# A change to a kernel

A Trainium2 kernel in raw Bass. Each change is traced through the code before it is run; then its result is given, and at the end why.

## The inputs

From the reference program:

~~~python
kernel_name = 'mk_prb_d2_jaxref_r8_7fa0b8'
~~~

The reference program's inputs, by name, type and shape:

~~~text
L0_attn_x: float32 [8, 512, 128]
L0_attn_Wk: float32 [128, 128]
L0_attn_Wq: float32 [128, 128]
L0_attn_Wv: float32 [128, 128]
L0_attn_Wo: float32 [128, 128]
L0_attn_bo: float32 [128]
L0_attn_kln_w: float32 [8]
L0_attn_kln_b: float32 [8]
L0_attn_qln_w: float32 [8]
L0_attn_qln_b: float32 [8]
L0_ffn_norm_gamma: float32 [128]
L0_ffn_slot_norm_gamma: float32 [128]
L0_ffn_slot_embeds: float32 [8, 64, 128]
L0_ffn_w1: float32 [8, 128, 512]
L0_ffn_b1: float32 [8, 512]
L0_ffn_w2: float32 [8, 512, 128]
L0_ffn_b2: float32 [8, 128]
L1_attn_w_q12: float32 [128, 256]
L1_attn_w_k12: float32 [128, 256]
L1_attn_w_v: float32 [128, 128]
L1_attn_lambda_q1: float32 [128]
L1_attn_lambda_k1: float32 [128]
L1_attn_lambda_q2: float32 [128]
L1_attn_lambda_k2: float32 [128]
L1_ffn_ln1_weight: float32 [128]
L1_ffn_ln1_bias: float32 [128]
L1_ffn_ln2_weight: float32 [128]
L1_ffn_ln2_bias: float32 [128]
L1_ffn_qkv_weight: float32 [256, 128]
L1_ffn_proj_weight: float32 [128, 128]
L1_ffn_router_weight: float32 [128, 8]
L1_ffn_moe_w1: float32 [8, 128, 512]
L1_ffn_moe_w2: float32 [8, 512, 128]
~~~

## The kernel

This version passes the check below. Parts that the changes do not touch are left out, as marked.

~~~python
from contextlib import ExitStack
import concourse.bass as bass
from concourse import mybir
ALU = mybir.AluOpType
ACT = mybir.ActivationFunctionType
F32 = mybir.dt.float32
F32R = mybir.dt.float32r
BF16 = mybir.dt.bfloat16
I32 = mybir.dt.int32
X = mybir.AxisListType.X
P = 128
B, T, D = 8, 512, 128
NT = T // P
TILES = B * NT
H, HD = 16, 8
ES, EXP, SLOTS = 512, 8, 64
HID = 512
NJ = HID // P
# ... lines 19 to 22 left out
CHUNK = 8
PAIRS = TILES // 2
A_TURN_BANKS = (0, 1, 6, 7)
RW = D + 2
CAP = 1280
class Chain:
    def __init__(self, eng, sem):
        self.eng, self.sem, self.start, self.n, self.it, self.per = eng, sem, 0, 0, 0, 0
    def loop(self, it, per):
        self.start, self.n, self.it, self.per = self.start + self.n, 0, it, per
    def end_loop(self, times):
        assert self.n == self.per, (self.n, self.per)
        self.start, self.n, self.it, self.per = self.start + times * self.per, 0, 0, 0
    def link(self, ins):
        self.n += 1
        ins.then_inc(self.sem, 1)
        self.eng.wait_ge(self.sem, self.it * self.per + (self.start + self.n))
def at(half, par, per, n):
    return half * (2 * per) + (par * per + n)
G = 4
NG = H // G
# ... lines 44 to 46 left out
QL = 64
class Rounds:
    def __init__(self, times, ahead, period, length, streams):
        items, self.early, self.period = [], set(), period
        for time, item in times:
# ... lines 52 to 55 left out
        self.order = [item for _, item in sorted(items)]
# ... lines 57 to 62 left out
    def passed(self, stream, it, ahead, kind, g, i):
        item = (kind, g % self.period, i)
        length = len(self.streams[stream])
        back = ahead + g // self.period - (item in self.early)
        n = self.streams[stream].index(item) + 1 if back else self.place(stream, it, item)
        return it * length + ((2 + back) * length + n)
    def place_before(self, stream, item, step, first, last=False):
# ... lines 70 to 82 left out
class Skip:
    def __init__(self, rounds, eng, sem, stream, times=1):
        self.eng, self.sem, self.names, self.times = eng, sem, rounds.streams[stream], times
        self.early = rounds.early
        self.past(-len(self.names))
    def past(self, given):
        n = given
        while n < len(self.names) and (n < 0 or self.names[n] not in self.early):
            n += 1
        if n > given:
            if given > 0:
                self.eng.wait_ge(self.sem, self.times * (len(self.names) + given))
            self.eng.sem_inc(self.sem, self.times * (n - given))
    def after(self, item):
        self.past(self.names.index(item) + 1)
# ... lines 98 to 106 left out
        for kind, times in OF_GROUP.items():
# ... lines 108 to 113 left out
        for kind, times in OF_BATCH.items():
            for n, time in enumerate(times):
                yield 8 * NG * b + time, (kind, b, n)
B_ROUNDS = Rounds(item_times(), AHEAD, PG, 8 * PG, {
# ... lines 118 to 122 left out
EARLY = B_ROUNDS.early
def pair_of_banks(unit):
    return B_ROUNDS.streams["unit"].index(unit) % 3
def c_item_times():
    for b in range(2):
# ... lines 128 to 130 left out
        for u in range(8):
            yield t0 + u, ("l", b, u)
            if u >= 4:
                yield t0 + u + 1.8, ("c", b, u)
# ... lines 135 to 141 stand in the diff
LAMBDA_INIT = 0.8
DSCALE = float(D) ** -0.25
SEEN = ((0, 3, 4, 7), (1, 2, 5, 6))
# ... lines 145 to 157 left out
        for m, early in enumerate((6.7, 5.3, 4.0, 3.3)):
# ... lines 159 to 201 left out
        self.order = [item for _, item in sorted(times)]
# ... lines 203 to 214 left out
        for c, (turn, hidden, output) in enumerate(((-2.5, 0, 2), (-1.5, 1, 4), (-0.8, 3, 5))):
# ... lines 216 to 218 left out
G_ROUNDS = Rounds(g_item_times(), 0, 2, 12, {
    "t": lambda x: x[0] == "t", "h": lambda x: x[0] == "h", "y": lambda x: x[0] == "y"})
def build(nc, x_in, wqkv_in, wo_in, bo_in, qlnw_in, qlnb_in, klnw_in, klnb_in, gam_in, sgam_in, slots_in,
          w1_in, b1_in, w2_in, b2_in, wq12_in, wk12_in, wv_in, lams_in,
          lnc_in, wqkv1_in, wproj_in, wr_in, mw1_in, mw2_in, out):
    ctx = ExitStack()
    with ctx:
        def sb(name, shape, dt=F32, at=None):
            return (at or ctx).enter_context(nc.sbuf_tensor(name, shape, dt))
        def sem(name):
            return ctx.enter_context(nc.semaphore(name))
        pair01 = [ctx.enter_context(nc.psum_tensor(f"banks{i}", [P, 2, 512], F32)) for i in range(4)]
        bank = [pair01[i // 2][:, i % 2, :] for i in range(8)]
# ... lines 232 to 242 left out
        turns = sem("turns")
# ... lines 244 to 253 left out
        memA = ctx.enter_context(ExitStack())
        wqkv = sb("wqkv", [P, 3 * D], at=memA)
        wcen = sb("wcen", [P, 3 * D], at=memA)
        wsum = sb("wsum", [P, 2 * H], at=memA)
        centre = sb("centre", [P, P], at=memA)
        xTA = sb("xTA", [P, 4, 2 * P], at=memA)
        sqA = sb("sqA", [P, 4, 2 * D], at=memA)
# ... lines 261 to 263 left out
        A_qp, A_qs = sem("A_qkv_in_psum"), sem("A_qkv_in_sbuf")
        A_sq, A_ss = sem("A_squares_ready"), sem("A_squares_summed")
        A_sd = sem("A_deviation_ready")
# ... lines 267 to 294 stand in the diff
        C_xf = sem("C_xf_sd")
        C_xg = sem("C_xg_ready")
# ... lines 297 to 303 stand in the diff
        C_pp, C_ps = sem("C_pair_psum"), sem("C_pair_sbuf")
        C_st, C_op, C_os = [sem("C_staged_even"), sem("C_staged_odd")], sem("C_out_psum"), sem("C_out_sbuf")
        C_crs = sem("C_sums_inverted")
        memC.close()
        memA.close()
        memB = ctx.enter_context(ExitStack())
        Bm = lambda name, shape, dt=F32: sb("B_" + name, shape, dt, at=memB)
# ... lines 311 to 388 left out
        xs = Fm("xs", [P, B, 2, NT, RW])
        xfs = Fm("xfs", [P, 2, T])
        rl, ra, rb, oh1, oh2 = (Fm(n, [P, 2, 2 * NT, EXP]) for n in ("rl", "ra", "rb", "oh1", "oh2"))
# ... lines 392 to 406 left out
        xh, xl = Fm("xh", [P, 2, CAP], F32R), Fm("xl", [P, 2, CAP], F32R)
        w1h, w1l = Fm("w1h", [P, 2, HID], F32R), Fm("w1l", [P, 2, HID], F32R)
# ... lines 409 to 427 left out
        block = ctx.enter_context(nc.Block())
        @block.sync
        def _(sp):
            for c in range(4):
                sp.dma_start(x[:, 8 * c:8 * c + 8, :], x_in[8 * c * P:(8 * c + 8) * P, :].rearrange(
                    "(i p) d -> p i d", p=P)).then_inc(s_x[c], 16)
            sp.dma_start(wo[:], wo_in).then_inc(s_w, 16)
# ... lines 435 to 455 stand in the diff
            with sp.Fori(0, B // 2) as hb:
                for par in range(2):
                    sp.wait_ge(C_op, at(hb, par, NT, NT))
                    sp.dma_start(cst[:, par, :, :].rearrange("p m n -> p (m n)"),
                                 comb_dram[bass.ds(hb * 2 + par, 1)].squeeze(0)).then_inc(C_st[par], 16)
            sp.wait_ge(B_const, 1)
            def spread_keys(it, first, last=False):
                skips = [Skip(B_ROUNDS, sp, B_kp[g], f"K{g}", 32) for g in range(NG)] if first else None
                for item in B_ROUNDS.streams["misc"]:
                    kind, g, _ = item
                    if kind != "K" or (first and item not in EARLY) or (last and item in EARLY):
                        continue
                    sp.wait_ge(B_me, B_ROUNDS.passed("misc", it, item in EARLY, kind, g, 0))
# ... lines 469 to 479 left out
            sp.sem_inc(B_end, 1)
# ... lines 481 to 510 left out
            sp.sem_inc(G_zf, 2)
            with sp.Fori(1, EXP // 2) as pr:
                for par in range(2):
                    sp.wait_ge(G_tp, G_ROUNDS.passed("t", pr - 1, False, "t", par, 2))
                    sp.wait_ge(G_id, at(pr, par, 1, 0) - 1)
                    load_rows(pr, par)
                    sp.wait_ge(G_yp, G_ROUNDS.passed("y", pr - 1, False, "y", par, 2))
                    load_weights(pr, par)
                    sp.wait_ge(G_zs[par], pr * (16 * CT))
                    sp.sem_inc(G_zf, 1)
            sp.wait_ge(G_x[0], 16 * (EXP // 2))
            sp.sem_inc(G_x[0], 16)
            sp.wait_ge(G_w[0], 32 * (EXP // 2))
            sp.sem_inc(G_w[0], 32)
# ... lines 525 to 535 left out
        def _(pool):
# ... lines 537 to 543 left out
            g.affine_select(out=centre[:], in_=centre[:], compare_op=ALU.not_equal, fill=1.0 - 1.0 / D, base=0,
                            pattern=[[-1, P]], channel_multiplier=1).then_inc(s_const, 1)
            for n in range(TILES):
                pool.wait_ge(A_qs, n + 1)
# ... lines 548 to 554 stand in the diff
            own.link(g.tensor_copy(identb[:], ident[:]))
            own.link(g.memset(mask_q[:], 0.0))
            own.link(g.affine_select(out=mask_q[:], in_=mask_q[:], compare_op=ALU.is_ge, fill=NEG, base=0,
                                     pattern=[[-1, P]], channel_multiplier=1))
# ... lines 559 to 572 left out
            def pool_round(it, first, last=False):
                skips = Skip(B_ROUNDS, pool, B_md, "m") if first else None
                def masked(item):
                    _, g_, kt = item
                    pool.wait_ge(B_ex, B_ROUNDS.passed("k", it, item in EARLY, "k", g_, 2 * kt + 1))
                    pool.sem_inc(turns, 1)
# ... lines 579 to 581 left out
                def normed(item, n, padded, ready):
                    _, b, step = item
                    ahead = item in EARLY
                    i0 = (it + ahead) * (2 * NT) + b * NT
                    dst = padded[:, b].rearrange("p t (h s) -> p (t h) s", s=QL)
                    if step == 0:
                        pool.wait_ge(B_mf, B_ROUNDS.passed("misc", it, ahead, "KZ"[1 - n], NG * b + NG - 1 - PG, 0))
                        pool.sem_inc(turns, 1)
                        if n == 0:
                            g.memset(dst[:, :, MAX_AT:MAX_AT + 2], 0.0)
                        src = qkv[:, bass.ds(i0, NT), n * D:(n + 1) * D].rearrange("p t (h c) -> p t h c", c=HD)
# ... lines 593 to 595 left out
                    elif step < 3:
                        pool.sem_inc(turns, 1)
# ... lines 598 to 612 left out
                for item in B_ROUNDS.order:
                    kind, b, n = item
                    ahead = item in EARLY
# ... lines 616 to 725 left out
            for e in range(EXP):
                pr, par = divmod(e, 2)
# ... lines 728 to 747 left out
        def _(dve):
# ... lines 749 to 785 left out
            for c in range(4):
                mine = slice(CHUNK * c, CHUNK * c + CHUNK)
# ... lines 788 to 794 left out
                v.tensor_copy(sd[:, mine], st[:, mine, 1]).then_inc(s_var, 1)
# ... lines 796 to 800 left out
                v.reciprocal(rstd[:, mine], sd[:, mine]).then_inc(A_rs, 1)
                while n < CHUNK * c - 4:
                    summed(n)
                    n += 1
            dve.wait_ge(A_rs, 4)
            token_factors()
# ... lines 807 to 812 stand in the diff
                for item in C_ROUNDS.order:
                    kind, b, u = item
                    ahead = item in C_ROUNDS.early
                    if first and not ahead:
                        continue
                    def wait(sem_, stream, *what):
                        dve.wait_ge(sem_, C_ROUNDS.passed(stream, it, ahead, *what))
                    if kind == "g":
                        wait(C_sp, "s", "s", b - 2, 0)
                        i0 = (it + ahead) * (2 * NT) + b * NT
                        for t in range(NT):
                            ins = v.tensor_scalar(xc[:, t, :], x[:, bass.ds(i0 + t, 1), :].squeeze(1),
# ... lines 825 to 828 left out
                        dve.sem_inc(C_xg, 1)
                    elif kind == "l":
                        wait(C_lg, "l", "l", b, u)
                        v.tensor_reduce(nmax[:, u % 4:u % 4 + 1], bank[2 + u % 4][:], X, ALU.max, negate=True
                                        ).then_inc(C_mx, 1)
                    elif kind == "c":
                        wait(C_ex, "l", "l", b, u)
# ... lines 836 to 838 left out
                    elif kind == "u" and u >= 4:
                        wait(C_tp, "turn", "u", b, u)
                        if u == 4:
                            wait(C_sp, "s", "s", b - 1, 0)
                        v.tensor_copy(disp[:, :, (u - 4) * P:(u - 3) * P],
                                      bank[C_TURN_BANKS[C_ROUNDS.streams["turn"].index(item) % 3]][:].rearrange(
                                          "p (t n) -> p t n", t=NT)).then_inc(C_td, 1)
                    if first and kind in skips and not (kind == "u" and u < 4):
                        skips[kind].after(item)
            dve_round_c(-1, True)
            with dve.Fori(0, B // 2) as it:
                own.loop(it, 2 * (2 + 4))
                dve_round_c(it, False)
            own.end_loop(B // 2)
            dve.wait_ge(A_sd, 1)
            dve.wait_ge(C_ex, 16 * (B // 2 + 2))
# ... lines 855 to 869 stand in the diff
                    for t in range(NT):
                        i = hb * (2 * NT) + (par * NT + t)
                        xi = x[:, bass.ds(i, 1), :].squeeze(1)
                        dve.wait_ge(C_op, at(hb, par, NT, t + 1) + 2 * NT)
                        v.scalar_tensor_tensor(out=xi, in0=bank[t][:, 0:D], scalar=crs[:, bass.ds(i, 1)], in1=xi,
                                               op0=ALU.mult, op1=ALU.add).then_inc(C_os, 1)
            def dve_round(it, first, last=False):
                skips = {"q": Skip(B_ROUNDS, dve, B_mx, "q"), "rows": Skip(B_ROUNDS, dve, B_m, "rows")} if first else None
                def max_q(item):
                    _, g, i = item
                    qt, hp = divmod(i, 2)
                    dve.wait_ge(B_s1, B_ROUNDS.passed("q", it, item in EARLY, "q", g, i))
                    v.tensor_reduce(mneg[:, g % 2, qt, 2 * hp:2 * hp + 2], banks2[pair_of_banks(item)][:, :, 0:(qt + 1) * P],
                                    X, ALU.max, negate=True).then_inc(B_mx, 1)
                def max_rows(item):
                    _, g, i = item
                    dve.wait_ge(B_mx, B_ROUNDS.passed("q", it, item in EARLY, "q", g, i))
                    rows = qs[:, g // NG, :, :].rearrange("p t (h s) -> p t h s", s=QL)[:, :, G * (g % NG):G * (g % NG) + G, :]
                    own.link(v.tensor_copy(rows[:, :, :, MAX_AT], mneg[:, g % 2, :, :]))
                    v.tensor_tensor(rows[:, :, :, MAX_AT + 1], mneg[:, g % 2, :, :], rows[:, :, :, MAX_AT],
                                    ALU.subtract).then_inc(B_m, 1)
                def normalise(g):
                    dve.wait_ge(B_mf, B_ROUNDS.passed("misc", it, False, "O", g, 0))
                    o = bank[6][:].rearrange("p (t h s) -> p t h s", t=NT, h=G)
                    own.link(v.reciprocal(orc[:], o[:, :, :, HD]))
                    if g % NG == 0:
                        dve.wait_ge(B_mf, B_ROUNDS.passed("misc", it, False, "A", g - 1, 0))
# ... lines 897 to 900 left out
                    dve.sem_inc(B_me, 1)
                def residual(g):
                    dve.wait_ge(B_mf, B_ROUNDS.passed("misc", it, False, "W", g, 0))
                    dve.wait_ge(B_bo, at(it, g // NG, 1, 1))
                    xb = x[:, bass.ds(it * (2 * NT) + (g // NG) * NT, NT), :].rearrange("p t d -> p (t d)")
                    own.link(v.tensor_tensor(xb, bank[6][:], xb, ALU.add))
                    dve.sem_inc(B_me, 1)
# ... lines 908 to 911 left out
                    dve.sem_inc(turns, 1)
# ... lines 913 to 1124 left out
            def dve_round_g(it, first):
                skips = {"t": Skip(G_ROUNDS, dve, G_ts, "t"), "y": Skip(G_ROUNDS, dve, G_ys, "y")} if first else None
                for item in G_ROUNDS.order:
# ... lines 1128 to 1130 left out
                    ahead = item in G_ROUNDS.early
                    n0, n = CHUNKS[c]
                    if kind == "t":
# ... lines 1134 to 1143 left out
                        cols = slice(n0 * P, (n0 + n) * P)
# ... lines 1145 to 1163 left out
            for b in range(B):
# ... lines 1165 to 1167 left out
                v.tensor_tensor(xb, xb, xs[:, b, 1, :, 0:D], ALU.add).then_inc(G_xr, 1)
        @block.scalar
        def _(act):
# ... lines 1171 to 1173 left out
            act.dma_start(gam[:], gam_in.partition_broadcast(P)).then_inc(C_in, 16)
            act.dma_start(sgam[:], sgam_in.partition_broadcast(P)).then_inc(C_in, 16)
            act.dma_start(se[:], slots_in.rearrange("(i p) d -> p i d", p=P)).then_inc(C_in, 16)
            act.wait_ge(s_const, 2)
            def turned(pair):
                act.wait_ge(A_xTp, pair + 1)
                if pair >= 4:
                    act.wait_ge(A_qp, 2 * (pair - 4) + 2)
                a.copy(xTA[:, pair % 4, :], bank[A_TURN_BANKS[pair % 4]][:, 0:2 * P]).then_inc(A_xTs, 1)
            def deviations(c):
                mine = slice(CHUNK * c, CHUNK * c + CHUNK)
                act.wait_ge(s_var, c + 1)
                a.activation(sd[:, mine], sd[:, mine], ACT.Sqrt, bias=eps[:, 0:1]).then_inc(s_sd, 1)
# ... lines 1187 to 1194 left out
            a.copy(wcen[:], bank[5][:, 0:3 * D]).then_inc(A_ws, 1)
            deviations(0)
            for n in range(TILES):
# ... lines 1198 to 1201 left out
                    deviations(n // CHUNK + 1)
                if n == 14:
                    act.wait_ge(C_ss, 1)
# ... lines 1205 to 1211 stand in the diff
                act.sem_inc(C_cw[par], 16)
            def act_round_c(it, first):
                skips = {"l": Skip(C_ROUNDS, act, C_ex, "l"), "s": Skip(C_ROUNDS, act, C_ss2, "s"),
                         "ta": Skip(C_ROUNDS, act, C_ta, "ta")} if first else None
                for item in C_ROUNDS.order:
                    kind, b, u = item
                    ahead = item in C_ROUNDS.early
                    if kind in "gc" or (kind == "u" and u >= 4) or (first and not ahead):
                        continue
                    def wait(sem_, stream, *what):
                        act.wait_ge(sem_, C_ROUNDS.passed(stream, it, ahead, *what))
                    if kind in "xu":
# ... lines 1224 to 1229 stand in the diff
                                act.wait_ge(C_cw[b], it * 16 + 16 * (1 + ahead))
                            a.copy(comb[:, b, :, u * P:(u + 1) * P], src.rearrange("p (m n) -> p m n", m=4)
                                   ).then_inc(C_ta, 1)
                    elif kind == "l":
                        wait(C_mx, "l", "l", b, u)
                        wait(C_tp, "turn", "u", b - (u < 4), (u - 4) % 8)
                        acc = csum[:, bass.ds((it + ahead) * (2 * NT) + b * NT + u, 1)] if u < 4 else esum[:, u % 4:u % 4 + 1]
                        a.activation(ec[:, u % 4, :], bank[2 + u % 4][:], ACT.Exp, bias=nmax[:, u % 4:u % 4 + 1],
# ... lines 1238 to 1263 stand in the diff
                skips = {n: Skip(B_ROUNDS, act, s_, n) for n, s_ in (("k", B_ex), ("ot", B_ot), ("misc", B_me))} if first else None
                def turned(item, dst):
                    kind, g, _ = item
                    act.wait_ge(B_mf, B_ROUNDS.passed("misc", it, item in EARLY, kind, g, 0))
                    if kind == "K":
                        act.wait_ge(B_kp[(g - 2) % NG], 32 * B_ROUNDS.passed(f"K{(g - 2) % NG}", it, item in EARLY, "K", g - 2, 0))
                    a.copy(dst, bank[6][:] if kind == "A" else bank[6][:].bitcast(BF16)).then_inc(B_me, 1)
                def expo(item):
                    _, g, i = item
                    kt, hp = divmod(i, 2)
                    act.wait_ge(B_s2, B_ROUNDS.passed("k", it, item in EARLY, "k", g, i))
                    act.wait_ge(B_pv, B_ROUNDS.passed("pv", it, item in EARLY, "pv", g - 1, kt))
# ... lines 1276 to 1278 left out
                def out_T(item):
                    _, g, kt = item
                    act.wait_ge(B_pv, B_ROUNDS.passed("pv", it, item in EARLY, "pv", g, kt))
                    a.copy(ot[:, g % 2, :], bank[7][:]).then_inc(B_ot, 1)
# ... lines 1283 to 1304 left out
            act.sem_inc(B_end, 1)
# ... lines 1306 to 1311 left out
            def turned(item):
                kind, a_, m = item
                n = D_PLAN.nth("misc", *item)
                src = misc_bank(n)
# ... lines 1316 to 1397 left out
            def act_round_g(it, first):
# ... lines 1399 to 1401 left out
                for item in G_ROUNDS.order:
# ... lines 1403 to 1406 left out
                    act.wait_ge(G_yp, G_ROUNDS.passed("y", it, False, "y", (3 * e + c - 2) // 3, (c - 2) % 3))
                    for m in range(NJ):
                        act.wait_ge(G_hp, NJ * G_ROUNDS.passed("h", it, False, "h", e, c) - (NJ - 1 - m))
                        a.activation(gh[:, (3 * e + c) % 2, m, 0:n], bank[m][:, 0:n], ACT.Gelu).then_inc(G_hs, 1)
# ... lines 1411 to 1419 left out
        def _(pe):
            t_ = nc.tensor
            pe.wait_ge(s_const, 2)
            def turn(pair):
                if pair % (CHUNK // 2) == 0:
                    pe.wait_ge(s_x[pair // (CHUNK // 2)], 16)
                if pair >= 4:
                    pe.wait_ge(A_xTs, pair - 3)
# ... lines 1428 to 1434 left out
            t_.matmul(bank[5][:, 0:3 * D], centre[:], wqkv[:], start=True, stop=True).then_inc(A_wp, 1)
            turn(2)
            pe.wait_ge(A_ws, 1)
            for n in range(TILES):
                if n % 2 == 0 and n // 2 + 3 < PAIRS:
                    turn(n // 2 + 3)
# ... lines 1441 to 1443 left out
                t_.matmul(bank[2 + n % 4][:, 0:3 * D], xTA[:, n // 2 % 4, n % 2 * P:(n % 2 + 1) * P], wcen[:], start=True,
                          stop=True).then_inc(A_qp, 1)
            pe.wait_ge(C_sn, 1)
            pe.wait_ge(A_xTs, PAIRS)
# ... lines 1448 to 1454 stand in the diff
                         "s": Skip(C_ROUNDS, pe, C_sp, "s")} if first else None
                for item in C_ROUNDS.order:
                    kind, b, u = item
                    ahead = item in C_ROUNDS.early
                    if kind in "gc" or (first and not ahead):
                        continue
                    def wait(sem_, stream, *what):
                        pe.wait_ge(sem_, C_ROUNDS.passed(stream, it, ahead, *what))
                    if kind in "xu":
                        before, earlier = C_ROUNDS.place_before("turn", item, 3, first)
                        if before:
                            by_act = before in C_ROUNDS.streams["ta"]
                            pe.wait_ge(C_ta if by_act else C_td,
                                       C_ROUNDS.value("ta" if by_act else "td", it, before, earlier))
                        if kind == "x":
                            wait(C_xg, "g", "g", b, 0)
                            blocks = [xg[:, b, t, :] for t in range(NT)]
                        else:
                            if u < 4:
                                wait(C_ex, "l", "l", b, u)
                            else:
                                wait(C_sc, "c", "c", b, u)
                            blocks = [ec[:, u % 4, m * P:(m + 1) * P] for m in range(4)]
                        dst = bank[C_TURN_BANKS[C_ROUNDS.streams["turn"].index(item) % 3]]
                        for n, blk in enumerate(blocks):
                            ins = t_.transpose(dst[:, n * P:(n + 1) * P], blk, ident[:])
                        ins.then_inc(C_tp, 1)
                    elif kind == "l":
                        before, earlier = C_ROUNDS.place_before("l", item, 4, first)
# ... lines 1484 to 1493 stand in the diff
                        for t in range(NT):
                            ins = t_.matmul(bank[6][:], xg[:, b, t, :], disp[:, t, :], start=(t == 0), stop=(t == NT - 1))
                        ins.then_inc(C_sp, 1)
                    if first:
                        skips["turn" if kind in "xu" else kind].after(item)
            pe_round_c(-1, True)
            with pe.Fori(0, B // 2) as it:
                pe_round_c(it, False)
# ... lines 1502 to 1533 stand in the diff
                for par in range(2):
                    pe.wait_ge(C_st[par], hb * 16 + 16)
                    for t in range(NT):
                        pe.wait_ge(C_os, at(hb, par, NT, t + 1))
                        for m in range(4):
                            ins = t_.matmul(bank[t][:, 0:D], cst[:, par, m, t * P:(t + 1) * P],
                                            eo[:, bass.ds(hb * 2 + par, 1), m, :].squeeze(1), start=(m == 0),
                                            stop=(m == 3))
                        ins.then_inc(C_op, 1)
            def pe_round(it, first, last=False):
# ... lines 1544 to 1551 left out
                def scores_q(item):
# ... lines 1553 to 1555 left out
                    if i == 0:
                        pe.wait_ge(B_me, B_ROUNDS.passed("misc", it, item in EARLY, "Q", g, 0))
                        pe.wait_ge(B_kp[g % NG], 32 * B_ROUNDS.passed(f"K{g % NG}", it, item in EARLY, "K", g, 0))
                    for h in range(2):
                        dst = banks2[ring][:, h, 0:(qt + 1) * P]
# ... lines 1561 to 1565 left out
                def scores_k(item):
# ... lines 1567 to 1569 left out
                    if i == 0:
                        pe.wait_ge(B_me, B_ROUNDS.passed("misc", it, item in EARLY, "Z", g, 0))
                    for h in range(2):
                        dst = banks2[ring][:, h, 0:T - kt * P]
# ... lines 1574 to 1589 left out
                def through_bank_6(item):
# ... lines 1591 to 1594 left out
                    if kind in "KQZ":
# ... lines 1596 to 1599 left out
                        src, halves = ks if kind == "K" else qs, bank[6][:].bitcast(BF16)
# ... lines 1601 to 1612 left out
                    for t in range(NT):
                        dst = bank[6][:, t * P:(t + 1) * P]
# ... lines 1615 to 1642 left out
            def through_misc(item):
                kind, a_, m = item
                n = D_PLAN.nth("misc", *item)
                dst = misc_bank(n)
# ... lines 1647 to 1736 left out
            def pe_round_g(it, first):
# ... lines 1738 to 1741 left out
                for item in G_ROUNDS.order:
                    kind, e, c = item
                    ahead = item in G_ROUNDS.early
# ... lines 1745 to 1820 left out
~~~

## The check

Each version is built for the chip and then run in the instruction-level simulator with its race detector on. The run must end, and the outputs must be finite and agree with the reference within bounds. A version can fail by a data race, a semaphore race, a deadlock, NaN or inf, wrong values, a read of memory that it has not written, or a refusal by the build. The simulator fills memory that was never written with NaN and refuses most reads of bytes that still belong to an earlier tile.

## Change 1, to the kernel above

~~~diff
--- before.py
+++ after.py
@@ -135,7 +135,7 @@
             yield t0 + u + (2.4 if u < 4 else 3.1), ("u", b, u)
         yield t0 + 11.4, ("s", b, 0)
 C_ROUNDS = Rounds(c_item_times(), 3.45, 2, 16, {
-    "g": lambda x: x[0] == "g", "turn": lambda x: x[0] in "xu", "l": lambda x: x[0] == "l",
+    "g": lambda x: x[0] == "g", "xl": lambda x: x[0] == "x", "turn": lambda x: x[0] in "xu", "l": lambda x: x[0] == "l",
     "c": lambda x: x[0] == "c", "s": lambda x: x[0] == "s",
     "ta": lambda x: x[0] == "x" or (x[0] == "u" and x[2] < 4), "td": lambda x: x[0] == "u" and x[2] >= 4})
 C_TURN_BANKS = (0, 1, 7)
@@ -267,28 +267,38 @@
         A_done = sem("A_rstd_ready")
         memC = ctx.enter_context(ExitStack())
         C = lambda name, shape, dt=F32: sb("C_" + name, shape, dt, at=memC)
-        ec = C("ec", [P, 4, 512])
-        xc = C("xc", [P, NT, D])
-        gam, sgam = C("gam", [P, D]), C("sgam", [P, D])
-        se, sn = C("se", [P, 4, D]), C("sn", [P, 4, D])
-        sns = C("sns", [P, 4, 3])
-        snT = C("snT", [P, ES])
         xf = C("xf", [P, TILES + 2 * NT])
         xfa = C("xfa", [P, 3, TILES])
-        xg = C("xg", [P, 2, NT, D])
-        xgT = C("xgT", [P, 2, T])
         nmax = C("nmax", [P, 4])
         esum, ersum = C("esum", [P, 4]), C("ersum", [P, 4])
-        disp = C("disp", [P, NT, ES])
-        comb = C("comb", [P, 2, 4, T])
-        slotsT = C("slotsT", [P, B, ES])
+        slh, sll = C("slots_h", [P, B, ES], F32R), C("slots_l", [P, B, ES], F32R)
         w1, w2 = C("w1", [P, 2, HID]), C("w2", [P, 2, NJ, D])
+        w1h, w1l = C("w1h", [P, 2, HID], F32R), C("w1l", [P, 2, HID], F32R)
+        w2h, w2l = C("w2h", [P, 2, NJ, D], F32R), C("w2l", [P, 2, NJ, D], F32R)
         b1, b2 = C("b1", [P, EXP * NJ]), C("b2", [P, EXP])
-        hT = C("hT", [P, NJ, 512])
-        pair = C("pair", [P, B, P])
         csum, crs = C("csum", [P, TILES + 2 * NT]), C("crs", [P, TILES])
-        eo = C("eo", [P, B, 4, D])
-        cst = C("cst", [P, 2, 4, T])
+        memC1 = ctx.enter_context(ExitStack())
+        C1 = lambda name, shape, dt=F32: sb("C1_" + name, shape, dt, at=memC1)
+        ec = C1("ec", [P, 4, 512])
+        xc = C1("xc", [P, NT, D])
+        gam, sgam = C1("gam", [P, D]), C1("sgam", [P, D])
+        se, sn = C1("se", [P, 4, D]), C1("sn", [P, 4, D])
+        sns = C1("sns", [P, 4, 3])
+        snh, snl = C1("sn_h", [P, ES], F32R), C1("sn_l", [P, ES], F32R)
+        xg = C1("xg", [P, 2, NT, D])
+        xgh, xgl, xgT = C1("xg_h", [P, 2, T], F32R), C1("xg_l", [P, 2, T], F32R), C1("xgT", [P, 2, T])
+        slT = C1("slotsT", [P, 2, ES])
+        disp = C1("disp", [P, NT, ES])
+        comb = C1("comb", [P, 2, 4, T])
+        memC1.close()
+        memC2 = ctx.enter_context(ExitStack())
+        C2 = lambda name, shape, dt=F32: sb("C2_" + name, shape, dt, at=memC2)
+        hT = C2("hT", [P, NJ, 512])
+        hh, hl = C2("hidden_h", [P, NJ, 512], F32R), C2("hidden_l", [P, NJ, 512], F32R)
+        pair = C2("pair", [P, B, P])
+        eo = C2("eo", [P, B, 4, D])
+        cst = C2("cst", [P, 2, 4, T])
+        memC2.close()
         C_in = sem("C_weights_in")
         C_ss, C_sd, C_snp, C_sns = sem("C_sn_sq"), sem("C_sn_sd"), sem("C_snT_psum"), sem("C_snT_sbuf")
         C_sn = sem("C_sn_ready")
@@ -297,7 +307,10 @@
         C_tp, C_ta, C_td = sem("C_turned_in_psum"), sem("C_turned_act"), sem("C_turned_dve")
         C_lg, C_mx, C_ex, C_sc = sem("C_logits"), sem("C_max"), sem("C_exp"), sem("C_scaled")
         C_sp, C_ss2 = sem("C_slots_psum"), sem("C_slots_sbuf")
-        C_w = [sem("C_w_even"), sem("C_w_odd")]
+        C_xl, C_sl, C_snl = sem("C_xgT_low"), sem("C_slots_low"), sem("C_snT_low")
+        C_w1, C_w2 = [sem("C_w1_even"), sem("C_w1_odd")], [sem("C_w2_even"), sem("C_w2_odd")]
+        C_w1h, C_w1s, C_w2s = sem("C_w1_high"), sem("C_w1_split"), sem("C_w2_split")
+        C_hl = sem("C_hidden_split")
         C_cw = [sem("C_comb_stored_even"), sem("C_comb_stored_odd")]
         C_hp, C_hs = sem("C_hidden_psum"), sem("C_hidden_sbuf")
         C_ep, C_es = sem("C_expert_psum"), sem("C_expert_sbuf")
@@ -435,21 +448,23 @@
             sp.dma_start(bo[:], bo_in.partition_broadcast(P)).then_inc(s_w, 16)
             sp.dma_start(b1[:], b1_in).then_inc(s_w, 16)
             sp.dma_start(b2[:], b2_in).then_inc(s_w, 16)
-            def expert_weights(pr, par):
-                sp.dma_start(w1[:, par, :], w1_in[bass.ds(pr * (2 * P) + par * P, P), :]).then_inc(C_w[par], 16)
-                sp.dma_start(w2[:, par, :, :], w2_in[bass.ds(pr * (2 * HID) + par * HID, HID), :].rearrange(
-                    "(j p) d -> p j d", p=P)).then_inc(C_w[par], 16)
-            expert_weights(0, 0)
-            expert_weights(0, 1)
+            def expert_weights(e):
+                if e >= 2:
+                    sp.wait_ge(C_w1s, e - 1)
+                sp.dma_start(w1[:, e % 2, :], w1_in[e * P:(e + 1) * P, :]).then_inc(C_w1[e % 2], 16)
+                if e >= 2:
+                    sp.wait_ge(C_w2s, e - 1)
+                sp.dma_start(w2[:, e % 2, :, :], w2_in[e * HID:(e + 1) * HID, :].rearrange("(j p) d -> p j d", p=P)
+                             ).then_inc(C_w2[e % 2], 16)
+            expert_weights(0)
+            expert_weights(1)
             with sp.Fori(0, B // 2) as hb:
                 for par in range(2):
                     sp.wait_ge(C_ta, C_ROUNDS.passed("ta", hb, False, "u", par, 3))
                     sp.dma_start(comb_dram[bass.ds(hb * 2 + par, 1)].squeeze(0),
                                  comb[:, par, :, :].rearrange("p m n -> p (m n)")).then_inc(C_cw[par], 16)
-            with sp.Fori(1, EXP // 2) as pr:
-                for par in range(2):
-                    sp.wait_ge(C_ep, at(pr, par, 1, 0))
-                    expert_weights(pr, par)
+            for e in range(2, EXP):
+                expert_weights(e)
             for par in range(2):
                 sp.wait_ge(C_cw[par], 16 * (B // 2) + 16)
             sp.sem_inc(C_op, 2 * NT)
@@ -548,7 +563,47 @@
                 if n >= 4:
                     pool.wait_ge(A_ss, n - 3)
                 g.tensor_tensor(sqA[:, n % 4, :], qkv[:, n, 0:2 * D], qkv[:, n, 0:2 * D], ALU.mult).then_inc(A_sq, 1)
-            pool.wait_ge(C_ps, 8 + 2)
+            def low_part(low, whole, high):
+                return g.tensor_tensor(low, whole, high.bitcast(F32), ALU.subtract)
+            pool.wait_ge(C_sns, 1)
+            low_part(snl[:], slT[:, 1, :], snh[:]).then_inc(C_snl, 1)
+            def pool_round_c(it, first):
+                skips = {"x": Skip(C_ROUNDS, pool, C_xl, "xl"), "s": Skip(C_ROUNDS, pool, C_sl, "s")} if first else None
+                for item in C_ROUNDS.order:
+                    kind, b, u = item
+                    ahead = item in C_ROUNDS.early
+                    if kind not in "xs" or (first and not ahead):
+                        continue
+                    if kind == "x":
+                        pool.wait_ge(C_ta, C_ROUNDS.passed("ta", it, ahead, "x", b, 0))
+                        pool.sem_inc(turns, 1)
+                        low_part(xgl[:, b, :], xgT[:, b, :], xgh[:, b, :]).then_inc(C_xl, 1)
+                    else:
+                        pool.wait_ge(C_ss2, C_ROUNDS.passed("s", it, ahead, "s", b, 0))
+                        pool.sem_inc(turns, 1)
+                        mine = bass.ds(it * 2 + b, 1)
+                        low_part(sll[:, mine, :].squeeze(1), slT[:, b, :], slh[:, mine, :].squeeze(1)).then_inc(C_sl, 1)
+                    if first:
+                        skips[kind].after(item)
+            pool_round_c(-1, True)
+            with pool.Fori(0, B // 2) as it:
+                pool_round_c(it, False)
+            def split_w1(e):
+                pool.wait_ge(C_w1h, e + 1)
+                low_part(w1l[:, e % 2, :], w1[:, e % 2, :], w1h[:, e % 2, :]).then_inc(C_w1s, 1)
+            def split_w2(e):
+                pool.wait_ge(C_w2[e % 2], 16 * (e // 2) + 16)
+                if e >= 2:
+                    pool.wait_ge(C_ep, NJ * (e - 1))
+                own.link(g.tensor_copy(w2h[:, e % 2], w2[:, e % 2]))
+                low_part(w2l[:, e % 2], w2[:, e % 2], w2h[:, e % 2]).then_inc(C_w2s, 1)
+            split_w1(0)
+            split_w1(1)
+            for e in range(EXP):
+                split_w2(e)
+                if e + 2 < EXP:
+                    split_w1(e + 2)
+            pool.wait_ge(C_ps, 8)
             pool.wait_ge(s_w, 16 * 4)
             for par in range(2):
                 pool.wait_ge(C_cw[par], 16 * (B // 2) + 16)
@@ -807,6 +862,9 @@
             while n < TILES:
                 summed(n)
                 n += 1
+            for e in range(2):
+                dve.wait_ge(C_w1[e], 16)
+                v.tensor_copy(w1h[:, e, :], w1[:, e, :]).then_inc(C_w1h, 1)
             def dve_round_c(it, first):
                 skips = {"g": Skip(C_ROUNDS, dve, C_xg, "g"), "l": Skip(C_ROUNDS, dve, C_mx, "l"),
                          "c": Skip(C_ROUNDS, dve, C_sc, "c"), "u": Skip(C_ROUNDS, dve, C_td, "td")} if first else None
@@ -855,15 +913,31 @@
             v.reciprocal(crs[:], csum[:, 0:TILES]).then_inc(C_crs, 1)
             v.reciprocal(rst8[:], rst8[:]).then_inc(A_done, 1)
             dve.wait_ge(s_w, 16 * 4)
-            dve.sem_inc(C_pp, 2)
-            with dve.Fori(0, EXP // 2) as pr:
-                for par in range(2):
-                    dve.wait_ge(C_ep, at(pr, par, 1, 1) + 1)
-                    if par == 0:
-                        dve.wait_ge(C_pp, pr * 2 + 2)
-                    v.tensor_scalar(pair[:, :, par * SLOTS:(par + 1) * SLOTS],
-                                    bank[4 + par][:].rearrange("p (b s) -> p b s", b=B),
-                                    b2[:, bass.ds(pr * 2 + par, 1)], None, ALU.add).then_inc(C_es, 1)
+            def split_hidden(e, j):
+                n = NJ * e + j + 1
+                dve.wait_ge(C_hs, n)
+                if j % 2:
+                    own.link(v.tensor_copy(hh[:, j, :], hT[:, j, :]))
+                v.tensor_tensor(hl[:, j, :], hT[:, j, :], hh[:, j, :].bitcast(F32), ALU.subtract).then_inc(C_hl, 1)
+            def expert_out(e):
+                dve.wait_ge(C_ep, NJ * e + NJ)
+                if e % 2 == 0:
+                    dve.wait_ge(C_pp, e)
+                v.tensor_scalar(pair[:, :, (e % 2) * SLOTS:(e % 2 + 1) * SLOTS], bank[4 + e % 2][:].rearrange("p (b s) -> p b s", b=B),
+                                b2[:, e:e + 1], None, ALU.add).then_inc(C_es, 1)
+            def round_w1(e):
+                dve.wait_ge(C_w1[e % 2], 16 * (e // 2) + 16)
+                if e >= 2:
+                    dve.wait_ge(C_hp, NJ * (e - 1))
+                v.tensor_copy(w1h[:, e % 2, :], w1[:, e % 2, :]).then_inc(C_w1h, 1)
+            for e in range(EXP + 1):
+                for j in range(NJ):
+                    if e < EXP:
+                        split_hidden(e, j)
+                    if j == 0 and 1 <= e < EXP - 1:
+                        round_w1(e + 1)
+                if e:
+                    expert_out(e - 1)
             dve.wait_ge(C_crs, 1)
             with dve.Fori(0, B // 2) as hb:
                 for par in range(2):
@@ -1205,7 +1279,8 @@
                     a.activation(sns[:, :, 1], sns[:, :, 0], ACT.Sqrt).then_inc(C_sd, 1)
             a.activation(xfa[:, 0, :], st[:, 0:TILES, 1], ACT.Sqrt, scale=float(D)).then_inc(C_xf, 1)
             act.wait_ge(C_snp, 1)
-            a.copy(snT[:], bank[0][:]).then_inc(C_sns, 1)
+            a.copy(snh[:], bank[0][:])
+            a.copy(slT[:, 1, :], bank[0][:]).then_inc(C_sns, 1)
             act.wait_ge(A_ss, TILES)
             a.activation(rst8[:], rst8[:], ACT.Sqrt, bias=eps[:, 0:1], scale=1.0 / HD).then_inc(A_sd, 1)
             for par in range(2):
@@ -1224,6 +1299,7 @@
                         wait(C_tp, "turn", kind, b, u)
                         src = bank[C_TURN_BANKS[C_ROUNDS.streams["turn"].index(item) % 3]][:]
                         if kind == "x":
+                            a.copy(xgh[:, b, :], src)
                             a.copy(xgT[:, b, :], src).then_inc(C_ta, 1)
                         else:
                             if u == 0:
@@ -1238,26 +1314,35 @@
                                      accum_out=acc).then_inc(C_ex, 1)
                     else:
                         wait(C_sp, "s", "s", b, 0)
-                        a.copy(slotsT[:, bass.ds(it * 2 + b, 1), :].squeeze(1), bank[6][:]).then_inc(C_ss2, 1)
+                        mine = bass.ds(it * 2 + b, 1)
+                        wait(C_sl, "s", "s", b - 2, 0)
+                        a.copy(slh[:, mine, :].squeeze(1), bank[6][:])
+                        a.copy(slT[:, b, :], bank[6][:]).then_inc(C_ss2, 1)
                     if first:
                         skips["ta" if kind in "xu" else kind].after(item)
             act_round_c(-1, True)
             with act.Fori(0, B // 2) as it:
                 act_round_c(it, False)
             act.wait_ge(s_w, 16 * 4)
-            act.sem_inc(C_ep, 1)
-            with act.Fori(0, EXP // 2) as pr:
-                for par in range(2):
-                    act.wait_ge(C_ep, at(pr, par, 1, 1))
-                    for j in range(NJ):
-                        act.wait_ge(C_hp, at(pr, par, NJ, j + 1))
-                        a.activation(hT[:, j, :], bank[j][:], ACT.Gelu,
-                                     bias=b1[:, bass.ds(pr * (2 * NJ) + (par * NJ + j), 1)]).then_inc(C_hs, 1)
-                for q in range(2):
-                    act.wait_ge(C_pp, pr * 2 + (q + 1) + 2)
-                    a.copy(eo[:, 4 * q:4 * q + 4, bass.ds(pr, 1), :].squeeze(2),
-                           bank[6 + q][:].rearrange("p (b d) -> p b d", b=4)).then_inc(C_ps, 1)
-            act.wait_ge(C_ps, 8 + 2)
+            def hidden(e, j):
+                act.wait_ge(C_hp, NJ * e + j + 1)
+                if e:
+                    act.wait_ge(C_ep, NJ * (e - 1) + j + 1)
+                bias = b1[:, e * NJ + j:e * NJ + j + 1]
+                if j % 2 == 0:
+                    a.activation(hh[:, j, :], bank[j][:], ACT.Gelu, bias=bias)
+                a.activation(hT[:, j, :], bank[j][:], ACT.Gelu, bias=bias).then_inc(C_hs, 1)
+            def pair_out(q):
+                for half in range(2):
+                    act.wait_ge(C_pp, 2 * q + half + 1)
+                    a.copy(eo[:, 4 * half:4 * half + 4, q, :], bank[6 + half][:].rearrange("p (b d) -> p b d", b=4)).then_inc(C_ps, 1)
+            for e in range(EXP):
+                for j in range(NJ):
+                    hidden(e, j)
+                if e % 2 == 1 and e >= 3:
+                    pair_out(e // 2 - 1)
+            pair_out(EXP // 2 - 1)
+            act.wait_ge(C_ps, 8)
             for n, w in enumerate((qlnw_in, klnw_in, qlnb_in, klnb_in)):
                 act.dma_start(ln8[:, n, :], w.partition_broadcast(P)).then_inc(B_in, 16)
             def act_round(it, first, last=False):
@@ -1448,7 +1533,7 @@
             for i in range(4):
                 ins = t_.transpose(bank[0][:, i * P:(i + 1) * P], sn[:, i, :], ident[:])
             ins.then_inc(C_snp, 1)
-            pe.wait_ge(C_sns, 1)
+            pe.wait_ge(C_snl, 1)
             pe.wait_ge(A_qs, TILES)
             def pe_round_c(it, first):
                 skips = {"turn": Skip(C_ROUNDS, pe, C_tp, "turn"), "l": Skip(C_ROUNDS, pe, C_lg, "l"),
@@ -1484,10 +1569,15 @@
                         if before:
                             pe.wait_ge(C_ex, C_ROUNDS.value("l", it, before, earlier))
                         if u == 0:
-                            wait(C_ta, "ta", "x", b, 0)
+                            wait(C_xl, "xl", "x", b, 0)
                         k = (u % 4) * P
-                        left, right = (xgT[:, b, k:k + P], snT[:]) if u < 4 else (snT[:, k:k + P], xgT[:, b, :])
-                        t_.matmul(bank[2 + u % 4][:], left, right, start=True, stop=True).then_inc(C_lg, 1)
+                        if u < 4:
+                            (lh, ll), (rh, rl) = (xgh[:, b, k:k + P], xgl[:, b, k:k + P]), (snh[:], snl[:])
+                        else:
+                            (lh, ll), (rh, rl) = (snh[:, k:k + P], snl[:, k:k + P]), (xgh[:, b, :], xgl[:, b, :])
+                        t_.matmul(bank[2 + u % 4][:], lh, rh, start=True, stop=False)
+                        t_.matmul(bank[2 + u % 4][:], lh, rl, start=False, stop=False)
+                        t_.matmul(bank[2 + u % 4][:], ll, rh, start=False, stop=True).then_inc(C_lg, 1)
                     else:
                         wait(C_td, "td", "u", b, 7)
                         wait(C_ss2, "s", "s", b - 1, 0)
@@ -1502,32 +1592,47 @@
             pe.wait_ge(C_ss2, 2 * (B // 2 + 2))
             pe.wait_ge(C_ex, 16 * (B // 2 + 2))
             pe.wait_ge(C_ta, 10 * (B // 2 + 2))
-            pe.sem_inc(C_hs, 4)
-            pe.sem_inc(C_es, 2)
-            pe.sem_inc(C_ps, 2)
-            with pe.Fori(0, EXP // 2) as pr:
-                for par in range(2):
-                    e = pr * (2 * SLOTS) + par * SLOTS
-                    pe.wait_ge(C_w[par], pr * 32 + 32)
-                    for j in range(NJ):
-                        pe.wait_ge(C_hs, at(pr, par, NJ, j + 1))
-                        t_.matmul(bank[j][:], w1[:, par, j * P:(j + 1) * P], slotsT[:, :, bass.ds(e, SLOTS)],
-                                  start=True, stop=True).then_inc(C_hp, 1)
-                    pe.wait_ge(C_es, at(pr, par, 1, 1))
-                    for j in range(NJ):
-                        pe.wait_ge(C_hs, at(pr, par, NJ, j + 1) + 4)
-                        ins = t_.matmul(bank[4 + par][:], w2[:, par, j, :], hT[:, j, :], start=(j == 0),
-                                        stop=(j == NJ - 1))
-                    ins.then_inc(C_ep, 1)
-                pe.wait_ge(C_es, pr * 2 + 4)
+            pe.wait_ge(C_sl, 2 * (B // 2 + 2))
+            def three_products(dst, left, right, first, last):
+                (lh, ll), (rh, rl) = left, right
+                t_.matmul(dst, lh, rh, start=first, stop=False)
+                t_.matmul(dst, lh, rl, start=False, stop=False)
+                return t_.matmul(dst, ll, rh, start=False, stop=last)
+            def hidden(e, j):
+                if j == 0:
+                    pe.wait_ge(C_w1s, e + 1)
+                if e:
+                    pe.wait_ge(C_hs, NJ * (e - 1) + j + 1)
+                mine, cols = slice(e * SLOTS, (e + 1) * SLOTS), slice(j * P, (j + 1) * P)
+                three_products(bank[j][:], (w1h[:, e % 2, cols], w1l[:, e % 2, cols]), (slh[:, :, mine], sll[:, :, mine]),
+                               True, True).then_inc(C_hp, 1)
+            def output(e, j):
+                if j == 0:
+                    pe.wait_ge(C_w2s, e + 1)
+                    if e >= 2:
+                        pe.wait_ge(C_es, e - 1)
+                pe.wait_ge(C_hl, NJ * e + j + 1)
+                three_products(bank[4 + e % 2][:], (w2h[:, e % 2, j, :], w2l[:, e % 2, j, :]), (hh[:, j, :], hl[:, j, :]),
+                               j == 0, j == NJ - 1).then_inc(C_ep, 1)
+            def turn_pair(q):
+                pe.wait_ge(C_es, 2 * q + 2)
                 for bb in range(B):
-                    if bb % 4 == 0:
-                        pe.wait_ge(C_ps, pr * 2 + (bb // 4 + 1))
+                    if bb % 4 == 0 and q:
+                        pe.wait_ge(C_ps, 2 * (q - 1) + bb // 4 + 1)
                     ins = t_.transpose(bank[6 + bb // 4][:, (bb % 4) * P:(bb % 4 + 1) * P], pair[:, bb, :], ident[:])
                     if bb % 4 == 3:
                         ins.then_inc(C_pp, 1)
+            for e in range(EXP + 1):
+                for j in range(NJ):
+                    if e:
+                        output(e - 1, j)
+                    if e < EXP:
+                        hidden(e, j)
+                    if j == 1 and e % 2 == 1 and e >= 3:
+                        turn_pair(e // 2 - 1)
+            turn_pair(EXP // 2 - 1)
             skips = {n: Skip(B_ROUNDS, pe, s_, n) for n, s_ in (("q", B_s1), ("k", B_s2), ("pv", B_pv), ("misc", B_mf))}
-            pe.wait_ge(C_ps, 8 + 2)
+            pe.wait_ge(C_ps, 8)
             pe.wait_ge(s_w, 16 * 4)
             pe.sem_inc(C_os, 4)
             with pe.Fori(0, B // 2) as hb:
~~~

### Trace

1. The diff, in order.
- `C_ROUNDS` gains stream "xl".
- The C buffers divide into C (whole phase), C1 (routing) and C2 (experts); C2 reuses C1's bytes. F32R high/low copies appear: `slh/sll`, `w1h/w1l`, `w2h/w2l`, `snh/snl`, `xgh/xgl`, `hh/hl`.
- New semaphores: `C_xl`, `C_sl`, `C_snl`, `C_w1`, `C_w2`, `C_w1h`, `C_w1s`, `C_w2s`, `C_hl`.
- SP loads expert weights in an unrolled loop.
- Pool forms low parts, in round C and per expert.
- DVE rounds w1, splits the hidden tile and writes `pair`.
- ACT makes high copies; its expert loop is unrolled.
- PE issues three products per matmul and interleaves output(e-1,j) with hidden(e,j).

2. Space. The old C total is 120896 bytes. The new one is C 58384 plus C1 64560 = 122944; C2 is 61440. Growth is 2048 bytes.

3. Does C2 overwrite C1 bytes in use? `hT` covers `ec`; `hh` covers `xc`, `gam`, `sgam`, `se`, `sn`, `sns` and part of `snh`; `eo` and `cst` reach into `xgl`, `xgT`, `slT`, `disp` and `comb`. PE waits for `C_ss2` 12, `C_ex` 96, `C_ta` 60 and `C_sl` 12 before the first `C_hp`, and ACT writes `hh` only after `C_hp`. Pool's `C_sl` begins at 4 from Skip and receives 8, giving 12. The `cst` DMA follows `expert_weights(7)`, which waits for `C_w2s` >= 6, hence `C_ep` >= 16, and follows the `C_cw` waits of 80. Those overlays are ordered.

4. `slT[:, 1, :]` first holds sn. Could ACT's slot copy at it=0, b=1 overwrite it before Pool reads it? Pool's read increments `C_snl`; PE waits for that before round C, and ACT waits for PE's `C_sp`. At it=1, b=0, the `C_sl` wait is 5 = 4 + 1, met by Pool's first slot split. Closed.

5. `xgT/xgh/xgl`: Pool waits for `C_ta`; PE at u=0 waits for `C_xl`. The next ACT write waits for `C_tp`, which PE raises after the logits that waited for `C_xl`. Closed.

6. Expert loop, trip 0. Pool performs w1(0), w1(1), w2(0), w1(2). w1(2) needs `C_w1h` 3, so DVE `round_w1(2)` at e=1, j=0, after split_hidden(1,0), which needs `C_hs` 5. ACT needs `C_hp` 5 and `C_ep` 1; PE's output(0,0) needs `C_w2s` 1 and `C_hl` 1. All are available, and SP's w1 load for e=2 needs only `C_w1s` 1. No cycle.

7. Middle trip, e=3. PE's turn_pair(0) needs `C_es` 2, from DVE's expert_out(1) at the end of e=2. expert_out(2) waits for `C_pp` 2. ACT's pair_out(0) waits for 1 and 2. Last trip: turn_pair(3) needs `C_es` 8, from expert_out(7), and `C_ps` 5 and 6, from pair_out(2). The final `C_ps` is 8. Counts agree.

8. PSUM: hidden(e,j) waits for `C_hs` 4(e-1)+j+1 before rewriting bank j; banks 4 and 5 wait for `C_es` e-1. Each group's first product has start=True, and groups that are open together stand in different banks. The PSUM page of the Trainium skill says a `first_mm` clears bits only over its own bank and quadrants, so no group harms another.

9. Hidden operands: ACT hidden(e,j) waits for `C_ep` 4(e-1)+j+1; that output waited for `C_hl`, so DVE and PE have finished with `hT`, `hh`, `hl`. Pool's operands are all in SBUF. Legal.

10. New names: who owns `w1h`? The C section binds `w1h, w1l = C("w1h", ...), C("w1l", ...)`. Further down in the same `build` function stands the unchanged line `w1h, w1l = Fm("w1h", [P, 2, HID], F32R), Fm("w1l", [P, 2, HID], F32R)`. Both bind the same Python locals. The engine functions are defined after `block = ctx.enter_context(nc.Block())`, which is after the Fm line. Closures read a variable's current binding, so `v.tensor_copy(w1h[:, e, :], w1[:, e, :])`, Pool's `low_part(w1l...)` and PE's hidden products all use the F-phase buffers. The 8 KiB reserved in C is never touched. Shape and dtype match, so the build does not object.

11. Where do the Fm bytes lie? Before `w1h`, the printed Fm buffers are `xs` 33280, `xfs` 4096, five routing tiles 2560, and `xh`+`xl` 20480: 60416 bytes, plus left-out ones. The F base is left out too; memory of closed phases is reused, as memB shows by opening after `memC.close()` and `memA.close()`. If F starts where A started, the C1/C2 area runs from about 70 KB to about 135 KB past that base, and `slh/sll` lie just below it. `w1h/w1l` then begin at 60 KB or more, most likely inside live C buffers. A place above the C extent would be harmless; the printed lines do not exclude it.

12. What happens with an overlap? DVE writes `w1h` for e=0 and 1 before round C, and PE reads it only at hidden(0,0), so a routing buffer written meanwhile destroys it. Later `round_w1(e)` waits only for `C_w1` and `C_hp`, and `split_w1` only for `C_w1h`. Neither waits for all the readers of `slh/sll`, `hT/hh/hl`, `eo`, or the `cst` that SP loads. Pool's `w1l` store for a later expert can thus meet a PE read or an ACT write of the same bytes with nothing between them. No semaphore was designed for that pair.

13. A second exposure: `crs` moved from the end of C to about C offset 58,300, and DVE reads it during the combine while Pool, past `C_ps` 8, already writes B buffers. The B layout is left out, so this stays open.

14. Weighing: semaphore counts, PSUM groups and the C1/C2 overlay hold. The rebinding of `w1h/w1l` is certain; its harm depends on an unseen F address but is likely. The race detector would meet unordered accesses to shared SBUF bytes before outputs are compared; wrong values are the next possibility. Forecast: a data race.

Verdict before the run: it fails with a data race (chance of passing: 23 in 100).

### Result

The version read memory that it had not written, or went out of bounds.

~~~text
RuntimeError: Attempt to read data for sbuf tensor C1_sn_h (id: 48) accessed memory that's potentially conflicting with
  - F_w1h (line 227, 
~~~

## Trying a fix

Step 10 found it. The message's F_w1h, with line 227 the shared allocation in `sb`, is the buffer DVE really fills before routing; its bytes conflict with C1_sn_h (id 48), read in routing. C needs names of its own; `w2h/w2l` likely meet the same slip in left-out lines.

~~~diff
--- before.py
+++ after.py
@@ -274,6 +274,6 @@
         slh, sll = C("slots_h", [P, B, ES], F32R), C("slots_l", [P, B, ES], F32R)
         w1, w2 = C("w1", [P, 2, HID]), C("w2", [P, 2, NJ, D])
-        w1h, w1l = C("w1h", [P, 2, HID], F32R), C("w1l", [P, 2, HID], F32R)
-        w2h, w2l = C("w2h", [P, 2, NJ, D], F32R), C("w2l", [P, 2, NJ, D], F32R)
+        cw1h, cw1l = C("w1h", [P, 2, HID], F32R), C("w1l", [P, 2, HID], F32R)
+        cw2h, cw2l = C("w2h", [P, 2, NJ, D], F32R), C("w2l", [P, 2, NJ, D], F32R)
         b1, b2 = C("b1", [P, EXP * NJ]), C("b2", [P, EXP])
         csum, crs = C("csum", [P, TILES + 2 * NT]), C("crs", [P, TILES])
@@ -591,11 +591,11 @@
             def split_w1(e):
                 pool.wait_ge(C_w1h, e + 1)
-                low_part(w1l[:, e % 2, :], w1[:, e % 2, :], w1h[:, e % 2, :]).then_inc(C_w1s, 1)
+                low_part(cw1l[:, e % 2, :], w1[:, e % 2, :], cw1h[:, e % 2, :]).then_inc(C_w1s, 1)
             def split_w2(e):
                 pool.wait_ge(C_w2[e % 2], 16 * (e // 2) + 16)
                 if e >= 2:
                     pool.wait_ge(C_ep, NJ * (e - 1))
-                own.link(g.tensor_copy(w2h[:, e % 2], w2[:, e % 2]))
-                low_part(w2l[:, e % 2], w2[:, e % 2], w2h[:, e % 2]).then_inc(C_w2s, 1)
+                own.link(g.tensor_copy(cw2h[:, e % 2], w2[:, e % 2]))
+                low_part(cw2l[:, e % 2], w2[:, e % 2], cw2h[:, e % 2]).then_inc(C_w2s, 1)
             split_w1(0)
             split_w1(1)
@@ -865,5 +865,5 @@
             for e in range(2):
                 dve.wait_ge(C_w1[e], 16)
-                v.tensor_copy(w1h[:, e, :], w1[:, e, :]).then_inc(C_w1h, 1)
+                v.tensor_copy(cw1h[:, e, :], w1[:, e, :]).then_inc(C_w1h, 1)
             def dve_round_c(it, first):
                 skips = {"g": Skip(C_ROUNDS, dve, C_xg, "g"), "l": Skip(C_ROUNDS, dve, C_mx, "l"),
@@ -930,5 +930,5 @@
                 if e >= 2:
                     dve.wait_ge(C_hp, NJ * (e - 1))
-                v.tensor_copy(w1h[:, e % 2, :], w1[:, e % 2, :]).then_inc(C_w1h, 1)
+                v.tensor_copy(cw1h[:, e % 2, :], w1[:, e % 2, :]).then_inc(C_w1h, 1)
             for e in range(EXP + 1):
                 for j in range(NJ):
@@ -1605,5 +1605,5 @@
                     pe.wait_ge(C_hs, NJ * (e - 1) + j + 1)
                 mine, cols = slice(e * SLOTS, (e + 1) * SLOTS), slice(j * P, (j + 1) * P)
-                three_products(bank[j][:], (w1h[:, e % 2, cols], w1l[:, e % 2, cols]), (slh[:, :, mine], sll[:, :, mine]),
+                three_products(bank[j][:], (cw1h[:, e % 2, cols], cw1l[:, e % 2, cols]), (slh[:, :, mine], sll[:, :, mine]),
                                True, True).then_inc(C_hp, 1)
             def output(e, j):
@@ -1613,5 +1613,5 @@
                         pe.wait_ge(C_es, e - 1)
                 pe.wait_ge(C_hl, NJ * e + j + 1)
-                three_products(bank[4 + e % 2][:], (w2h[:, e % 2, j, :], w2l[:, e % 2, j, :]), (hh[:, j, :], hl[:, j, :]),
+                three_products(bank[4 + e % 2][:], (cw2h[:, e % 2, j, :], cw2l[:, e % 2, j, :]), (hh[:, j, :], hl[:, j, :]),
                                j == 0, j == NJ - 1).then_inc(C_ep, 1)
             def turn_pair(q):
~~~

The expert lines now use the C buffers already counted in the space total, so nothing grows and no semaphore count changes. The later phase keeps its own names. What remains is a second fault that the first hid: `crs` now lies lower, at about C offset 58,300, and is read in the combine while Pool may write B buffers whose layout is left out. A pass is somewhat more likely than not. Chance of passing: 60 in 100.

The patched version failed with a data race.

~~~text
RaceCondition: Single-core race (core 0)
WRITE(B_kp) without proper synchronization with prior op READ(C_crs) which is DVE instruction #405, but this WRITE is only synchronized with DVE instructions through #404.
Prior Instruction I-2738 : DVE TensorScalarPtr out=[dt.float32@x_set:R[DVE_tmp_2736][[5120, 128], [1, 128]]] in=[dt.float32@banks0_set:[[1024, 128], [1, 128]], dt.float32@C_crs_set:R[DVE_tmp_2741][[32, 128], [1, 1]], dt.float32@x_set:R[DVE_tmp_2736][[5120, 128], [1, 128]]] op0=AluOpType.mult reverse0=False op1=AluOpType.add reverse1=False apply_transpose=False is_tensor_scalar_addr=False is_scalar_tensor_tensor=True is_tensor_tensor_scan=False negate_second_output=False  update:S[C_out_sbuf]++1
Current Instruction I-605 :  PL Memset wait:S[pool_own]>=16 out=[dt.bfloat16@B_kp_set:[[8192, 128], [1, 8192]]] mode=Const constant=0  update:S[B_constants]++1
~~~

### A second try, on top of the first

The first fault is gone; one that it hid now shows, foreseen in step 13. Prior instruction I-2738 is the combine's `v.scalar_tensor_tensor`, which reads C_crs and increments `C_out_sbuf`, that is `C_os`. Current instruction I-605 is Pool's memset of B_kp. The diff moved `crs` from about offset 88,100 of the old C section to about 58,300, under a `B_` buffer; `eo` moved down as well, from about 88,200 to about 87,100. Pool waits only for `C_ps` 8, which precedes the combine. PE gives `C_os` 4 and the combine gives 32, so Pool has to wait for 36 = TILES + 4. A wait covers `crs`, `eo` and `cst` whatever the B layout, where a new address would rest on unseen lines. ACT's `ln8` loads start behind the same `C_ps` 8 and likely fill a B buffer, so they get the same wait.

~~~diff
--- before.py
+++ after.py
@@ -605,4 +605,5 @@
                     split_w1(e + 2)
             pool.wait_ge(C_ps, 8)
+            pool.wait_ge(C_os, TILES + 4)
             pool.wait_ge(s_w, 16 * 4)
             for par in range(2):
@@ -1344,4 +1345,5 @@
             pair_out(EXP // 2 - 1)
             act.wait_ge(C_ps, 8)
+            act.wait_ge(C_os, TILES + 4)
             for n, w in enumerate((qlnw_in, klnw_in, qlnb_in, klnb_in)):
                 act.dma_start(ln8[:, n, :], w.partition_broadcast(P)).then_inc(B_in, 16)
~~~

At 36 every combine step has finished reading `crs`, and each followed PE's reads of `eo` and `cst`. The combine needs only PE, DVE and SP, and ACT and Pool have given their parts before the new waits, so no cycle arises. The total of 36 is exact in the printed lines. What remains is a further fault in left-out lines, such as one more name bound twice or a later count. A pass is likely. Chance of passing: 80 in 100.

The patched version passed the check.

The pass bears out the second fault: with `C_os` 36 ahead of it, Pool no longer meets the combine's reads. It was not run on a chip. The waits may add more order than needed, which the left-out B layout would decide: all later Pool work and ACT's `ln8` loads lose their overlap with the combine. The ACT wait and `cw2h/cw2l` guess at left-out lines and were not tested alone. The allocation of `crs` is another place to mend. "Pool waits only for `C_ps` 8" is false: it also waits for `s_w` 64 and `C_cw` 80, neither of which orders the combine.

## Why change 1 failed

Two rules decide, both from the code. A closure uses the binding that a name has when the closure runs; before the change C had no `w1h`, so the later phase's binding harmed nothing. Closing `memC` frees addresses without ordering anything; the old, higher place of `crs` must have kept it clear of Pool's early store, since the old Pool waits did not cover the combine either.

The first would harm a chip: rounded weights and `snh` cannot share bytes through round C. The second could, depending on timing: a zero stored over `crs` before its read spoils a combine factor.

The trace in hindsight. Step 10 found the rebinding and step 11 the probable overlap. Step 12 followed only "a routing buffer written meanwhile destroys it" and later unordered stores, and step 14 ranked a race first. The opposite direction was printed: DVE claims the bytes before round C, and `snh` is read before and during it. By the check's own text the simulator refuses most reads of bytes that still belong to an earlier tile, and every read of `snh` comes before the expert loop.

Step 11 also put `slh/sll` "just below" the C1 area. They end at about C offset 33,400, while C1 starts at about 58,400. From the printed A and C sizes, `snh` starts at least 11904 + 58384 + 15408 = 85696 bytes past the A base.

Step 13 left open what became the second fault. It placed the old `crs` at "the end of C", though `eo` and `cst` stood after it, but it named the right pair: DVE's combine and Pool's early B stores. A missing order could have been named without the B layout, since no printed Pool wait covers the combine. The first fault stopped the run before this one could show.

The expert-loop races of step 12 rested on the F addresses and go with the rename.

To carry over. When a change adds a buffer name to a long build function, search the whole function for any other binding of that name that takes effect before the closures that use it run. If the rebound buffer shares bytes with a live one, look first for the earliest read of those bytes. When a change moves a buffer that is read late in its phase, check that the next phase's first writers wait for that read, not merely that the old address was safe.
